# A change to a kernel

A Trainium2 kernel in raw Bass. Each change is traced through the code before it is run; then its result is given, and at the end why.

## The inputs

From the reference program:

~~~python
kernel_name = 'mk_cond_resid_d2_seqx_r4_3ade89'
~~~

The reference program's inputs, by name, type and shape:

~~~text
x: float32 [128, 64, 1024]
cond_128: float32 [128, 128]
fside_S_0: float32 [64]
L0_cond_weight: float32 [64, 16, 9]
L0_cond_c_weight: float32 [64, 128]
L1_cond_W0: float32 [128, 128]
L1_cond_b0: float32 [128]
L1_cond_W1: float32 [128, 128]
L1_cond_b1: float32 [128]
L1_cond_W2: float32 [128, 8]
L1_cond_b2: float32 [8]
L1_cond_weight: float32 [8, 64, 64, 1]
L1_cond_bias_k: float32 [8, 64]
~~~

## The kernel

This version passes the check below.

~~~python
from contextlib import ExitStack
import numpy as np
import concourse.bass as bass
from concourse import mybir
F32 = mybir.dt.float32
ALU = mybir.AluOpType
ACT = mybir.ActivationFunctionType
AX = mybir.AxisListType
P = 128
NS, C, L = 128, 64, 1024
G, TAPS, PAD = 4, 9, 4
CG = C // G
KQ = 2
CC = CG // KQ
PH = 4
NT = 3
S = 8
NU = NS // S
PR = S // 2
NP = NS // 2
H = L // 2
Q = H // 2
NJ = Q // PH
KE = 8
D = 128
XW = H + 2 * PAD
BANK = 512
RT = 4
RO = 4
CH = C // (RT * RO)
CK = 80
MLP_PARTS = {"condt": NS, "w0": D, "w1": D, "w2": KE, "b0": 1, "b1": 1, "fside": 1, "cw": C, "b2": KE}
MLP_COLS = sum(MLP_PARTS.values())
SHARE_PARTS = {"eye": P, "turn": RO, "same": CG, "parity": 2, "pairs": NP}
SHARE_COLS = sum(SHARE_PARTS.values())
def build(nc, x, conv_w, mlp, share, const_w, mix_w, out):
    ctx = ExitStack()
    with ctx:
        def sb(name, shape, dt=F32):
            return ctx.enter_context(nc.sbuf_tensor(name, shape, dt))
        def ps(name, shape):
            return ctx.enter_context(nc.psum_tensor(name, shape, F32))
        def sem(name):
            return ctx.enter_context(nc.semaphore(name))
        xin = [sb(f"xin{i}", [P, CC, XW]) for i in range(2)]
        xph = [[sb(f"xph{i}{c}", [P, G, S // 2, NJ + 2, 2]) for c in range(2)] for i in range(2)]
        ycol = sb("ycol", [P, 2, S // 2, NJ // 16, PH, G, 8])
        ynat = [sb(f"ynat{i}", [P, 2, PH, 2, S // 2, NJ]) for i in range(2)]
        zout = sb("zout", [P, PR, L])
        mixt = sb("mixt", [P, C, NS])
        mixv = [sb(f"mixv{i}", [P, S, C]) for i in range(2)]
        wraw = sb("wraw", [P, NT * G + 1, C])
        wsum = wraw[:, 0:NT * G].rearrange("p (b g) c -> p b g c", b=NT)
        mlps = sb("mlps", [P, MLP_COLS])
        cut = dict(zip(MLP_PARTS, np.cumsum([0, *MLP_PARTS.values()])))
        condt, w0s, w1s, w2s, b0s, b1s, fsides, cws, b2s = (mlps[:, cut[n]:cut[n] + MLP_PARTS[n]] for n in MLP_PARTS)
        shares = sb("shares", [P, SHARE_COLS])
        at = dict(zip(SHARE_PARTS, np.cumsum([0, *SHARE_PARTS.values()])))
        eye, turn, same, parity, pairs = (shares[:, at[n]:at[n] + SHARE_PARTS[n]] for n in SHARE_PARTS)
        ones = sb("ones", [1, P])
        warm = sb("warm", [P, 1])
        negmax, esum, erec = sb("negmax", [P, 1]), sb("esum", [P, 1]), sb("erec", [P, 1])
        expv = sb("expv", [P, KE])
        att = sb("att", [P, RT * RO, KE])
        beta = sb("beta", [CK, NS])
        gsides = sb("gsides", [P, 2, C])
        gam = sb("gam", [P, NP])
        gamu = [sb(f"gamu{i}", [P, PR]) for i in range(2)]
        gprod = zout[:, 0, 0:KE * C].rearrange("p (e c) -> p e c", e=KE)
        attt = zout[:, 0, KE * C:].rearrange("p (o b) -> p o b", o=RO)
        mixw = zout[:, 1, 0:CH * C].rearrange("p (a c) -> p a c", a=CH)
        consts = zout[0:CK, 1, 2 * CH * C:]
        h1, h2 = zout[:, 2, 0:NS], zout[:, 2, NS:2 * NS]
        still = zout[:, 3, 0:BANK]
        yps = ps("yps", [P, G * BANK])
        zps = ps("zps", [P, 4 * BANK])
        gps = zps[:, 2 * BANK:3 * BANK]
        sps = zps[:, 3 * BANK:4 * BANK]
        x_in = [sem(f"x_in{i}") for i in range(2)]
        x_first = sem("x_first")
        z_out = [sem(f"z_out{o}") for o in range(PR)]
        mlp_in, share_in, const_in, w_in, mix_in = (
            sem(n) for n in ("mlp_in", "share_in", "const_in", "w_in", "mix_in"))
        zeroed, stilled, oned = sem("zeroed"), sem("stilled"), sem("oned")
        margins = sem("margins")
        turned = sem("turned")
        conv_begun, conv_done = sem("conv_begun"), sem("conv_done")
        ycol_made = sem("ycol_made")
        ynat_made = sem("ynat_made")
        mixv_made = sem("mixv_made")
        gam_mm = sem("gam_mm")
        gam_made = sem("gam_made")
        mix_begun, mix_done = sem("mix_begun"), sem("mix_done")
        z_made = sem("z_made")
        z_act, z_dve = sem("z_act"), sem("z_dve")
        last_conv, last_cols, last_nat, last_mixes = (
            sem(n) for n in ("last_conv", "last_cols", "last_nat", "last_mixes"))
        w_sum = sem("w_sum")
        mm = sem("mm")
        act_mlp = sem("act_mlp")
        soft = sem("soft")
        beta_mm = sem("beta_mm")
        beta_made = sem("beta_made")
        const_eye = sem("const_eye")
        mix_eye = sem("mix_eye")
        const_mm = sem("const_mm")
        const_out = sem("const_out")
        const_sum = sem("const_sum")
        gam_cut = sem("gam_cut")
        agg_mm = sem("agg_mm")
        agg_out = sem("agg_out")
        def x_block(u, k, t, at, n):
            return x.rearrange("(u t s) (g k c) l -> u t k (s g) c l", t=2, s=S // 2, k=KQ, c=CC)[
                bass.ds(u, 1), t, k][:, :, :, at:at + n].rearrange("u q c l -> (u q) c l")
        def x_places(slot, i, k, t, at, n):
            first = C * i + 32 * k + t
            return xin[slot][first:C * i + 32 * k + 32:2][:, :, at - H * i + PAD:at - H * i + PAD + n]
        x_from, x_to = (0, H - PAD), (H + PAD, L)
        x_cut = [i * H + Q + PAD for i in range(2)]
        def x_piece(slot, u, i, k, t, part=None):
            at, to = ((x_from[i], x_to[i]) if part is None else
                      ((x_from[i], x_cut[i]), (x_cut[i], x_to[i]))[part])
            return x_places(slot, i, k, t, at, to - at), x_block(u, k, t, at, to - at)
        def z_rows(u, o):
            return out.rearrange("(b s) c l -> b (s c) l", s=2)[bass.ds(PR * u + o, 1)].rearrange("b p l -> (b p) l")
        last_pairs = (0, 2, 1, 3)
        def y_last(g):
            return yps[:, 2 * BANK * (g % 2):2 * BANK * (g % 2) + 2 * BANK].rearrange(
                "p (i h f) -> p h i f", i=2, h=2)[:, 0]
        def z_last(o):
            return (yps, zps)[o % 2][:, 2 * BANK * (o // 2):2 * BANK * (o // 2) + 2 * BANK].rearrange(
                "p (c f) -> p c f", c=2)
        def out_last(o):
            return xin[0].rearrange("p c l -> p (c l)")[:, L * o:L * o + L]
        block = ctx.enter_context(nc.Block())
        @block.sync
        def _(sp):
            def load(u, slot):
                if not (isinstance(u, int) and u < 2):
                    sp.wait_ge(turned, 2 * u - 2)
                for k in range(KQ):
                    for t in range(2):
                        sp.dma_start(*x_piece(slot, u, 0, k, t)).then_inc(x_in[slot], 16)
            def store(u, o):
                sp.wait_ge(z_made, 8 * u + 2 * o + 2)
                sp.dma_start(z_rows(u, o), zout[:, o]).then_inc(z_out[o], 16)
            sp.dma_start(mlps[:], mlp).then_inc(mlp_in, 16)
            for k in range(KQ):
                for t in range(2):
                    sp.dma_start(*x_piece(0, 0, 0, k, t, 0)).then_inc(x_first, 16)
            sp.dma_start(shares[:], share).then_inc(share_in, 16)
            for k in range(KQ):
                for t in range(2):
                    sp.dma_start(*x_piece(0, 0, 0, k, t, 1)).then_inc(x_in[0], 16)
            sp.dma_start(wraw[:], conv_w).then_inc(w_in, 16)
            sp.dma_start(consts, const_w).then_inc(const_in, 16)
            load(1, 1)
            load(2, 0)
            load(3, 1)
            for u in range(2):
                store(u, 0)
                store(u, 1)
                load(u + 4, u % 2)
                store(u, 2)
                store(u, 3)
            with sp.Fori(3, NU // 2) as i:
                for c in range(2):
                    store(2 * i + c - 4, 0)
                    store(2 * i + c - 4, 1)
                    load(2 * i + c, c)
                    store(2 * i + c - 4, 2)
                    store(2 * i + c - 4, 3)
            for u in range(NU - 4, NU - 1):
                for o in range(PR):
                    store(u, o)
            for n, o in enumerate(last_pairs):
                sp.wait_ge(z_act, n + 1)
                sp.wait_ge(z_dve, n + 1)
                sp.dma_start(z_rows(NU - 1, o), out_last(o)).then_inc(z_out[o], 16)
            for o in range(PR):
                sp.wait_ge(z_out[o], 16 * NU)
        @block.gpsimd
        def _(pool):
            def matrices(u, slot):
                if not (isinstance(u, int) and u < 2):
                    pool.wait_ge(z_made, 8 * u - 8)
                if isinstance(u, int) and u == 0:
                    pool.wait_ge(agg_out, 4 * CH)
                nc.gpsimd.tensor_copy(mixv[slot][:], mixt[:, :, bass.ds(S * u, S)].rearrange("p c b -> p b c")
                                      ).then_inc(mixv_made, 1)
                if isinstance(u, int) and u == 0:
                    pool.wait_ge(gam_made, 1)
                nc.gpsimd.tensor_copy(gamu[slot][:], gam[:, bass.ds(PR * u, PR)]).then_inc(gam_cut, 1)
            nc.gpsimd.memset(still, 0.0).then_inc(stilled, 1)
            nc.gpsimd.memset(warm[:], 0.0).then_inc(zeroed, 1)
            nc.gpsimd.memset(ones[:], 1.0).then_inc(oned, 1)
            pool.wait_ge(soft, 2)
            nc.gpsimd.tensor_scalar(att[:], expv[:].unsqueeze(1).broadcast_to([P, RT * RO, KE]),
                                    erec[:], None, ALU.mult).then_inc(soft, 1)
            pool.wait_ge(share_in, 16)
            pool.wait_ge(mix_in, 16)
            for a in range(CH):
                own = mixw[:, a].rearrange("p (h g c) -> p h g c", h=2, g=G)[:, :, a]
                nc.gpsimd.tensor_tensor(own, own, same.rearrange("p (h c) -> p h c", h=2), ALU.add).then_inc(mix_eye, 1)
            pool.wait_ge(w_in, 16)
            nc.gpsimd.tensor_tensor(wsum[:, 1], wsum[:, 1], wraw[:, NT * G:].broadcast_to([P, G, C]),
                                    ALU.add).then_inc(w_sum, 1)
            pool.wait_ge(const_in, 16)
            experts = consts[0:C].rearrange("p (e c) -> p e c", e=KE)
            nc.gpsimd.tensor_tensor(experts, experts, eye[0:C, 0:C].unsqueeze(1).broadcast_to([C, KE, C]),
                                    ALU.add).then_inc(const_eye, 1)
            pool.wait_ge(const_out, 1)
            pool.wait_ge(soft, 2)
            nc.gpsimd.tensor_tensor(gprod, gprod, expv[:].unsqueeze(2).broadcast_to([P, KE, C]),
                                    ALU.mult).then_inc(const_sum, 1)
            for k, n in enumerate((4, 2, 1)):
                pool.wait_ge(const_sum, k + 1)
                nc.gpsimd.tensor_tensor(gprod[:, 0:n], gprod[:, 0:n], gprod[:, n:2 * n], ALU.add).then_inc(const_sum, 1)
            pool.wait_ge(const_sum, 4)
            for k in range(2):
                nc.gpsimd.tensor_scalar(gsides[:, k], gprod[:, 0], erec[:], parity[:, k:k + 1],
                                        ALU.mult, ALU.mult).then_inc(const_sum, 1)
            matrices(0, 0)
            matrices(1, 1)
            with pool.Fori(1, NU // 2) as i:
                for c in range(2):
                    matrices(2 * i + c, c)
        @block.scalar
        def _(act):
            def load(u, slot):
                if not (isinstance(u, int) and u < 2):
                    act.wait_ge(turned, 2 * u - 2)
                for k in range(KQ):
                    for t in range(2):
                        act.dma_start(*x_piece(slot, u, 1, k, t)).then_inc(x_in[slot], 16)
            def evacuate(u, slot, o):
                if o == 0:
                    act.wait_ge(gam_cut, u + 1)
                act.wait_ge(mix_done, 4 * u + o + 1)
                if not (isinstance(u, int) and u < 1):
                    act.wait_ge(z_out[o], 16 * u)
                for c in range(2):
                    at = 2 * BANK * (o % 2) + BANK * c
                    nc.scalar.activation(
                        zout[:, o].rearrange("p (i c j q) -> p c i j q", i=2, c=2, q=PH)[:, c],
                        zps[:, at:at + BANK].rearrange("p (q i j) -> p i j q", q=PH, i=2),
                        ACT.Identity, bias=gamu[slot][:, o:o + 1]).then_inc(z_made, 1)
            def gather(a, i):
                act.wait_ge(agg_mm, 8 * a + 4 * i + 4)
                for d in range(2):
                    at = RT * RO * (2 * a + d) + 2 * RO * i
                    for h in range(2):
                        nc.scalar.activation(mixt[C * h:C * h + C, at:at + 2 * RO].rearrange("p c b -> p (c b)"),
                                             zps[C * d:C * d + C, 2 * BANK * i:2 * BANK * i + 2 * BANK],
                                             ACT.Copy).then_inc(agg_out, 1)
            for k in range(KQ):
                for t in range(2):
                    act.dma_start(*x_piece(0, 0, 1, k, t, 0)).then_inc(x_first, 16)
            act.wait_ge(zeroed, 1)
            nc.scalar.activation(warm[:], warm[:], ACT.Gelu)
            for t in range(2):
                act.dma_start(*x_piece(0, 0, 1, 0, t, 1)).then_inc(x_in[0], 16)
            act.wait_ge(mlp_in, 16)
            act.wait_ge(mm, 1)
            nc.scalar.activation(h1, sps[:, 0:NS], ACT.Gelu, bias=b0s).then_inc(act_mlp, 1)
            for t in range(2):
                act.dma_start(*x_piece(0, 0, 1, 1, t, 1)).then_inc(x_in[0], 16)
            act.wait_ge(mm, 2)
            nc.scalar.activation(h2, sps[:, NS:2 * NS], ACT.Gelu, bias=b1s).then_inc(act_mlp, 1)
            act.wait_ge(soft, 1)
            nc.scalar.activation(expv[:], sps[:, 2 * NS:2 * NS + KE], ACT.Exp, bias=negmax[:],
                                 accum_out=esum[:]).then_inc(act_mlp, 1)
            act.dma_start(mixw, mix_w).then_inc(mix_in, 16)
            act.wait_ge(beta_mm, 1)
            nc.scalar.activation(beta[0:C], gps[0:C, 0:NS], ACT.Identity, bias=fsides[0:C]).then_inc(beta_made, 1)
            load(1, 1)
            gather(0, 0)
            gather(0, 1)
            load(2, 0)
            gather(1, 0)
            gather(1, 1)
            act.wait_ge(const_mm, 1)
            nc.scalar.activation(gprod.rearrange("p e c -> p (e c)"), gps, ACT.Copy).then_inc(const_out, 1)
            act.wait_ge(gam_mm, 1)
            nc.scalar.activation(gam[:], gps[:, 0:NP], ACT.Copy).then_inc(gam_made, 1)
            for o in range(PR):
                evacuate(0, 0, o)
                if o % 2 == 1:
                    load(3 + o // 2, 1 - o // 2)
            for o in range(PR):
                evacuate(1, 1, o)
                if o == 1:
                    load(5, 1)
            with act.Fori(3, NU // 2) as i:
                for c in range(2):
                    for o in range(PR):
                        evacuate(2 * i + c - 4, c, o)
                        if o == 1:
                            load(2 * i + c, c)
            for u in range(NU - 4, NU - 1):
                for o in range(PR):
                    evacuate(u, u % 2, o)
            act.wait_ge(gam_cut, NU)
            act.wait_ge(turned, 2 * NU - 2)
            for n, o in enumerate(last_pairs):
                act.wait_ge(last_mixes, n + 1)
                nc.scalar.activation(
                    out_last(o).rearrange("p (i c j q) -> p c i j q", i=2, c=2, q=PH)[:, 0],
                    z_last(o)[:, 0].rearrange("p (q i j) -> p i j q", q=PH, i=2),
                    ACT.Identity, bias=gamu[1][:, o:o + 1]).then_inc(z_act, 1)
        @block.vector
        def _(dve):
            def phases(u, slot, c):
                if isinstance(u, int) and u == 0:
                    if c == 0:
                        dve.wait_ge(margins, 4)
                        dve.wait_ge(x_first, 128)
                    else:
                        dve.wait_ge(x_in[0], 128)
                else:
                    if c == 0:
                        dve.wait_ge(x_in[slot], 64 * u + 128 - 64 * slot)
                    if not (isinstance(u, int) and u < 2):
                        dve.wait_ge(conv_done, 4 * u - 4)
                nc.vector.transpose(
                    xph[slot][c][:].rearrange("q g s j t -> q j s g t"),
                    xin[slot][:, :, Q * c:Q * c + Q + 2 * PH].rearrange("q c (j p) -> q j c p", p=PH)).then_inc(turned, 1)
            def y_columns(u, g):
                dve.wait_ge(conv_done, 4 * u + g + 1)
                if g == 0 and not (isinstance(u, int) and u < 1):
                    dve.wait_ge(ynat_made, 2 * u)
                nc.vector.transpose(
                    ycol[:, :, :, :, :, g].rearrange("p i s j q c -> p (i s j) q c"),
                    yps[:, 2 * BANK * (g % 2):2 * BANK * (g % 2) + 2 * BANK].rearrange(
                        "p (n j t) -> p n t j", j=16, t=2)).then_inc(ycol_made, 1)
            def y_natural(u, slot, i):
                if i == 0:
                    dve.wait_ge(ycol_made, 4 * u + 4)
                    if not (isinstance(u, int) and u < 2):
                        dve.wait_ge(mix_done, 4 * u - 4)
                nc.vector.transpose(
                    ynat[slot][:, :, :, i].rearrange("p t q s (j l) -> p (s j) q t l", l=16),
                    ycol[:, i].rearrange("p s j q g c -> p (s j q g c)")).then_inc(ynat_made, 1)
            for i in range(2):
                nc.vector.memset(xin[i][0:C, :, 0:PAD], 0.0).then_inc(margins, 1)
                nc.vector.memset(xin[i][C:P, :, H + PAD:], 0.0).then_inc(margins, 1)
            nc.vector.memset(beta[C:CK], 1.0).then_inc(beta_made, 1)
            dve.wait_ge(mm, 3)
            nc.vector.tensor_reduce(negmax[:], sps[:, 2 * NS:2 * NS + KE], AX.X, ALU.max, negate=True).then_inc(soft, 1)
            dve.wait_ge(act_mlp, 3)
            nc.vector.reciprocal(erec[:], esum[:]).then_inc(soft, 1)
            phases(0, 0, 0)
            dve.wait_ge(mm, 4)
            nc.vector.tensor_tensor(attt, sps[:, 0:NS].unsqueeze(1).broadcast_to([P, RO, NS]),
                                    turn.unsqueeze(2).broadcast_to([P, RO, NS]), ALU.mult).then_inc(soft, 1)
            phases(0, 0, 1)
            y_columns(0, 0)
            y_columns(0, 1)
            phases(1, 1, 0)
            y_columns(0, 2)
            phases(1, 1, 1)
            y_columns(0, 3)
            y_natural(0, 0, 0)
            y_natural(0, 0, 1)
            def step(u, slot, more=True):
                for g in range(G):
                    y_columns(u, g)
                    if more and g < 2:
                        phases(u + 1, 1 - slot, g)
                for i in range(2):
                    y_natural(u, slot, i)
            for u in range(1, 3):
                step(u, u % 2)
            with dve.Fori(2, NU // 2) as i:
                for c in range(2):
                    step(2 * i - 1 + c, 1 - c)
            y_columns(NU - 1, 0)
            y_columns(NU - 1, 1)
            dve.wait_ge(ycol_made, 4 * NU - 2)
            dve.wait_ge(mix_done, 4 * NU - 8)
            for sh in range(2):
                for g in (2, 3):
                    dve.wait_ge(last_conv, 2 * sh + g - 1)
                    for i in range(2):
                        nc.vector.transpose(
                            ycol[:, i, 2 * sh:2 * sh + 2, :, :, g].rearrange("p s j q c -> p (s j) q c"),
                            y_last(g)[:, i].rearrange("p (n j t) -> p n t j", j=16, t=2)).then_inc(last_cols, 1)
                dve.wait_ge(last_cols, 4 * sh + 4)
                for i in range(2):
                    nc.vector.transpose(
                        ynat[1][:, :, :, i, 2 * sh:2 * sh + 2].rearrange("p t q s (j l) -> p (s j) q t l", l=16),
                        ycol[:, i, 2 * sh:2 * sh + 2].rearrange("p s j q g c -> p (s j q g c)")).then_inc(last_nat, 1)
            dve.wait_ge(gam_cut, NU)
            for n, o in enumerate(last_pairs):
                dve.wait_ge(last_mixes, n + 1)
                nc.vector.tensor_scalar(
                    out_last(o).rearrange("p (i c j q) -> p c i j q", i=2, c=2, q=PH)[:, 1],
                    z_last(o)[:, 1].rearrange("p (q i j) -> p i j q", q=PH, i=2),
                    gamu[1][:, o:o + 1], None, ALU.add).then_inc(z_dve, 1)
        @block.tensor
        def _(pe):
            def aggregate(a):
                for r in range(RT):
                    if a > 0 and r % 2 == 0:
                        pe.wait_ge(agg_out, 8 * a - 4 + 2 * r)
                    for d in range(2):
                        nc.tensor.matmul(zps[C * d:C * d + C, BANK * r:BANK * r + BANK],
                                         mixw[32 * r:32 * r + 32, 2 * a + d],
                                         attt[32 * r:32 * r + 32].rearrange("p o b -> p (o b)"),
                                         start=True, stop=True).then_inc(agg_mm, 1)
            def conv(u, slot, g, between=()):
                if g == 0:
                    pe.wait_ge(turned, 2 * u + 2)
                if not (isinstance(u, int) and u < 1 and g < 2):
                    pe.wait_ge(ycol_made, 4 * u + g - 1)
                pe.sem_inc(conv_begun, 1)
                for b in range(NT):
                    for i in range(2):
                        rows = slice(C * i, C * i + C)
                        for c in range(2):
                            at = 2 * BANK * (g % 2) + BANK * i
                            last = nc.tensor.matmul(
                                yps[C * c:C * c + C, at:at + BANK].rearrange("p (s f) -> p s f", s=S // 2),
                                wsum[rows, b, g],
                                xph[slot][c][rows, g, :, b:b + NJ].rearrange("p s j t -> p s (j t)"),
                                start=b == 0, stop=b == NT - 1)
                    if b == NT - 1:
                        last.then_inc(conv_done, 1)
                    if b < len(between) and between[b]:
                        between[b]()
            def mix(u, slot, o):
                if o == 0:
                    pe.wait_ge(ynat_made, 2 * u + 2)
                    pe.wait_ge(mixv_made, u + 1)
                if not (isinstance(u, int) and u < 1 and o < 2):
                    pe.wait_ge(z_made, 8 * u + 2 * o - 2)
                pe.sem_inc(mix_begun, 1)
                for c in range(2):
                    rows = slice(C * c, C * c + C)
                    at = 2 * BANK * (o % 2) + BANK * c
                    for s in range(2):
                        last = nc.tensor.matmul(
                            zps[C * s:C * s + C, at:at + BANK].rearrange("p (n j) -> p n j", j=NJ), mixv[slot][rows, 2 * o + s],
                            ynat[slot][rows, o // 2, :, :, 2 * (o % 2) + s].rearrange("p q i j -> p (q i) j"),
                            start=True, stop=True)
                last.then_inc(mix_done, 1)
            def conv_last(sh, g):
                if sh == 0:
                    pe.wait_ge(ycol_made, 4 * NU - 5 + g)
                else:
                    pe.wait_ge(last_cols, 2 * g - 2)
                for b in range(NT):
                    for i in range(2):
                        rows = slice(C * i, C * i + C)
                        for c in range(2):
                            last = nc.tensor.matmul(
                                y_last(g)[C * c:C * c + C, i].rearrange("p (s f) -> p s f", s=2),
                                wsum[rows, b, g],
                                xph[1][c][rows, g, 2 * sh:2 * sh + 2, b:b + NJ].rearrange("p s j t -> p s (j t)"),
                                start=b == 0, stop=b == NT - 1)
                last.then_inc(last_conv, 1)
            def mix_last(o):
                for c in range(2):
                    rows = slice(C * c, C * c + C)
                    for s in range(2):
                        last = nc.tensor.matmul(
                            z_last(o)[C * s:C * s + C, c].rearrange("p (n j) -> p n j", j=NJ), mixv[1][rows, 2 * o + s],
                            ynat[1][rows, o // 2, :, :, 2 * (o % 2) + s].rearrange("p q i j -> p (q i) j"),
                            start=True, stop=True)
                last.then_inc(last_mixes, 1)
            def step(u, slot):
                conv(u, slot, 0)
                conv(u, slot, 1)
                mix(u - 1, 1 - slot, 0)
                mix(u - 1, 1 - slot, 1)
                conv(u, slot, 2)
                conv(u, slot, 3)
                mix(u - 1, 1 - slot, 2)
                mix(u - 1, 1 - slot, 3)
            def keep_on(n):
                for _ in range(n):
                    nc.tensor.matmul(yps[:, 3 * BANK:3 * BANK + BANK // 2], still[:, 0:P], still[:, 0:BANK // 2],
                                     start=True, stop=True)
            def first_aggregate():
                pe.wait_ge(soft, 4)
                pe.wait_ge(beta_made, 2)
                pe.wait_ge(mix_eye, 2)
                pe.wait_ge(w_sum, 1)
                aggregate(0)
            def second_aggregate():
                pe.wait_ge(mix_eye, 4)
                aggregate(1)
            def output_constants():
                pe.wait_ge(const_eye, 1)
                pe.wait_ge(agg_out, 4 * CH)
                nc.tensor.matmul(gps, beta[:], consts, start=True, stop=True).then_inc(const_mm, 1)
            def pair_constants():
                pe.wait_ge(const_out, 1)
                pe.wait_ge(const_sum, 6)
                nc.tensor.matmul(gps[:, 0:NP], gsides[:].rearrange("p s c -> p (s c)"), pairs,
                                 start=True, stop=True).then_inc(gam_mm, 1)
            pe.wait_ge(stilled, 1)
            keep_on(4)
            pe.wait_ge(mlp_in, 16)
            nc.tensor.matmul(sps[:, 0:NS], w0s, condt, start=True, stop=True).then_inc(mm, 1)
            nc.tensor.matmul(gps[0:C, 0:NS], cws, condt, start=True, stop=True).then_inc(beta_mm, 1)
            pe.wait_ge(act_mlp, 1)
            nc.tensor.matmul(sps[:, NS:2 * NS], w1s, h1, start=True, stop=True).then_inc(mm, 1)
            pe.wait_ge(oned, 1)
            pe.wait_ge(act_mlp, 2)
            nc.tensor.matmul(sps[:, 2 * NS:2 * NS + KE], h2, w2s, start=True, stop=False)
            nc.tensor.matmul(sps[:, 2 * NS:2 * NS + KE], ones[:], b2s[0:1], start=False, stop=True).then_inc(mm, 1)
            pe.wait_ge(share_in, 16)
            pe.wait_ge(soft, 3)
            nc.tensor.matmul(sps[:, 0:NS], att[:].rearrange("p o e -> p (o e)"), eye,
                             start=True, stop=True).then_inc(mm, 1)
            pe.wait_ge(turned, 1)
            keep_on(6)
            pe.wait_ge(w_in, 16)
            conv(0, 0, 0, (first_aggregate,))
            conv(0, 0, 1, (None, None, second_aggregate))
            conv(0, 0, 2)
            conv(0, 0, 3, (None, None, output_constants))
            conv(1, 1, 0)
            conv(1, 1, 1, (None, None, pair_constants))
            mix(0, 0, 0)
            pe.wait_ge(gam_made, 1)
            mix(0, 0, 1)
            conv(1, 1, 2)
            conv(1, 1, 3)
            mix(0, 0, 2)
            mix(0, 0, 3)
            step(2, 0)
            with pe.Fori(2, NU // 2) as i:
                for c in range(2):
                    step(2 * i - 1 + c, 1 - c)
            conv(NU - 1, 1, 0)
            conv(NU - 1, 1, 1)
            mix(NU - 2, 0, 0)
            mix(NU - 2, 0, 1)
            for sh in range(2):
                conv_last(sh, 2)
                conv_last(sh, 3)
            mix(NU - 2, 0, 2)
            mix(NU - 2, 0, 3)
            pe.wait_ge(mixv_made, NU)
            pe.wait_ge(last_cols, 8)
            for o in last_pairs:
                pe.wait_ge(last_nat, 2 * (o % 2) + 2)
                if o % 2 == 1:
                    pe.wait_ge(z_made, 8 * NU - 10 + 2 * (o // 2))
                mix_last(o)
_p = np.arange(P)
K_CH = _p // 8 % 4 * CG + _p // 32 % 2 * 8 + _p % 8
def constants():
    c_in, phase_in = _p // PH % CG, _p % PH
    m = np.arange(C)
    c_out, phase_out = m // 32 * 8 + m % 8, m // 8 % PH
    residual = (c_in[:, None] == c_out) & (phase_in[:, None] == phase_out)
    parity = np.arange(NS)[:, None] % 2 == np.arange(2)
    pairs = np.arange(NS)[:, None] // 2 == np.arange(NP)
    turn = _p[:, None] // KE % RO == np.arange(RO)
    same = _p[:, None] // KE == np.arange(CG)
    return residual.astype(np.float32)[:, None], parity, pairs, turn, same
def conv_places(w):
    w = w.reshape(G, 2, 8, CG, TAPS).transpose(3, 0, 1, 2, 4)
    at = np.zeros((2, CG, PH, NT, G, 2, PH, 8), w.dtype)
    for b in range(NT):
        for p in range(PH):
            for q in range(PH):
                if 0 <= PH * b + p - q < TAPS:
                    at[:, :, p, b, :, :, q, :] = w[..., PH * b + p - q]
    return at.reshape(P, NT * G, C)
def side_by_side(parts, values):
    v, at = np.zeros((P, sum(parts.values())), np.float32), 0
    for name, n in parts.items():
        v[:len(values[name]), at:at + n] = values[name]
        at += n
    return v
def kernel(**inputs):
    import concourse.bacc as bacc
    from concourse.bass_utils import run_bass_kernel_spmd
    a = {n: np.asarray(v) for n, v in inputs.items()}
    residual, parity, pairs, turn, same = constants()
    mix_w = a["L1_cond_weight"].reshape(KE, CH, RT, RO, C).transpose(2, 3, 0, 1, 4).reshape(P, CH, C)[:, :, K_CH[:C]]
    const_w = np.zeros((CK, KE * C), np.float32)
    const_w[:C] = a["L1_cond_weight"].reshape(KE * C, C).T
    const_w[C] = a["L1_cond_bias_k"].reshape(-1)
    mlp = side_by_side(MLP_PARTS, {
        "condt": a["cond_128"].T, "w0": a["L1_cond_W0"], "w1": a["L1_cond_W1"], "w2": a["L1_cond_W2"],
        "b0": a["L1_cond_b0"][:, None], "b1": a["L1_cond_b1"][:, None], "fside": a["fside_S_0"][:, None],
        "cw": a["L0_cond_c_weight"].T, "b2": a["L1_cond_b2"][None]})
    share = side_by_side(SHARE_PARTS, {"eye": np.eye(P), "turn": turn, "same": same, "parity": parity, "pairs": pairs})
    arrays = {
        "x": a["x"], "conv_w": np.concatenate([conv_places(a["L0_cond_weight"]), residual], 1), "mlp": mlp,
        "share": share, "const_w": const_w, "mix_w": mix_w,
    }
    arrays = {f"in_{n}": np.ascontiguousarray(v) for n, v in arrays.items()}
    nc = bacc.Bacc("TRN2", target_bir_lowering=False, num_devices=1)
    args = [nc.dram_tensor(n, v.shape, mybir.dt.from_np(v.dtype), kind="ExternalInput").ap() for n, v in arrays.items()]
    args.append(nc.dram_tensor("out", (NS, C, L), F32, kind="ExternalOutput").ap())
    build(nc, *args)
    r = run_bass_kernel_spmd(nc, [arrays], core_ids=[0])
    return r.results[0]["out"]
~~~

## The check

Each version is built for the chip and then run in the instruction-level simulator with its race detector on. The run must end, and the outputs must be finite and agree with the reference within bounds. A version can fail by a data race, a semaphore race, a deadlock, NaN or inf, wrong values, a read of memory that it has not written, or a refusal by the build. The simulator fills memory that was never written with NaN and refuses most reads of bytes that still belong to an earlier tile.

## Change 1, to the kernel above

~~~diff
--- before.py
+++ after.py
@@ -47,7 +47,7 @@
         ycol = sb("ycol", [P, 2, S // 2, NJ // 16, PH, G, 8])
         ynat = [sb(f"ynat{i}", [P, 2, PH, 2, S // 2, NJ]) for i in range(2)]
         zout = sb("zout", [P, PR, L])
-        mixt = sb("mixt", [P, C, NS])
+        mixt = sb("mixt", [P, CH // 2, RT * RO, NS])
         mixv = [sb(f"mixv{i}", [P, S, C]) for i in range(2)]
         wraw = sb("wraw", [P, NT * G + 1, C])
         wsum = wraw[:, 0:NT * G].rearrange("p (b g) c -> p b g c", b=NT)
@@ -87,7 +87,7 @@
         conv_begun, conv_done = sem("conv_begun"), sem("conv_done")
         ycol_made = sem("ycol_made")
         ynat_made = sem("ynat_made")
-        mixv_made = sem("mixv_made")
+        mixv_made, mixv_crossed = sem("mixv_made"), sem("mixv_crossed")
         gam_mm = sem("gam_mm")
         gam_made = sem("gam_made")
         mix_begun, mix_done = sem("mix_begun"), sem("mix_done")
@@ -132,6 +132,10 @@
                 "p (c f) -> p c f", c=2)
         def out_last(o):
             return xin[0].rearrange("p c l -> p (c l)")[:, L * o:L * o + L]
+        def mix_places(slot, h, d):
+            return mixv[slot][C * h:C * h + C].rearrange("p b (a d c) -> p d b a c", a=CH // 2, d=2)[:, d]
+        def mix_values(u, d):
+            return mixt[C * d:C * d + C, :, :, bass.ds(S * u, S)].rearrange("p a c b -> p b a c")
         block = ctx.enter_context(nc.Block())
         @block.sync
         def _(sp):
@@ -185,9 +189,9 @@
                 if not (isinstance(u, int) and u < 2):
                     pool.wait_ge(z_made, 8 * u - 8)
                 if isinstance(u, int) and u == 0:
-                    pool.wait_ge(agg_out, 4 * CH)
-                nc.gpsimd.tensor_copy(mixv[slot][:], mixt[:, :, bass.ds(S * u, S)].rearrange("p c b -> p b c")
-                                      ).then_inc(mixv_made, 1)
+                    pool.wait_ge(agg_out, CH)
+                for h in range(2):
+                    nc.gpsimd.tensor_copy(mix_places(slot, h, h), mix_values(u, h)).then_inc(mixv_made, 1)
                 if isinstance(u, int) and u == 0:
                     pool.wait_ge(gam_made, 1)
                 nc.gpsimd.tensor_copy(gamu[slot][:], gam[:, bass.ds(PR * u, PR)]).then_inc(gam_cut, 1)
@@ -245,14 +249,14 @@
                         zout[:, o].rearrange("p (i c j q) -> p c i j q", i=2, c=2, q=PH)[:, c],
                         zps[:, at:at + BANK].rearrange("p (q i j) -> p i j q", q=PH, i=2),
                         ACT.Identity, bias=gamu[slot][:, o:o + 1]).then_inc(z_made, 1)
+            def cross(u, slot):
+                for h in range(2):
+                    nc.scalar.activation(mix_places(slot, h, 1 - h), mix_values(u, 1 - h),
+                                         ACT.Copy).then_inc(mixv_crossed, 1)
             def gather(a, i):
                 act.wait_ge(agg_mm, 8 * a + 4 * i + 4)
-                for d in range(2):
-                    at = RT * RO * (2 * a + d) + 2 * RO * i
-                    for h in range(2):
-                        nc.scalar.activation(mixt[C * h:C * h + C, at:at + 2 * RO].rearrange("p c b -> p (c b)"),
-                                             zps[C * d:C * d + C, 2 * BANK * i:2 * BANK * i + 2 * BANK],
-                                             ACT.Copy).then_inc(agg_out, 1)
+                nc.scalar.activation(mixt[:, a, 2 * RO * i:2 * RO * i + 2 * RO].rearrange("p c b -> p (c b)"),
+                                     zps[:, 2 * BANK * i:2 * BANK * i + 2 * BANK], ACT.Copy).then_inc(agg_out, 1)
             for k in range(KQ):
                 for t in range(2):
                     act.dma_start(*x_piece(0, 0, 1, k, t, 0)).then_inc(x_first, 16)
@@ -276,11 +280,14 @@
             load(1, 1)
             gather(0, 0)
             gather(0, 1)
-            load(2, 0)
             gather(1, 0)
             gather(1, 1)
             act.wait_ge(const_mm, 1)
             nc.scalar.activation(gprod.rearrange("p e c -> p (e c)"), gps, ACT.Copy).then_inc(const_out, 1)
+            act.wait_ge(agg_out, CH)
+            cross(0, 0)
+            cross(1, 1)
+            load(2, 0)
             act.wait_ge(gam_mm, 1)
             nc.scalar.activation(gam[:], gps[:, 0:NP], ACT.Copy).then_inc(gam_made, 1)
             for o in range(PR):
@@ -291,15 +298,19 @@
                 evacuate(1, 1, o)
                 if o == 1:
                     load(5, 1)
+                    cross(2, 0)
             with act.Fori(3, NU // 2) as i:
                 for c in range(2):
                     for o in range(PR):
                         evacuate(2 * i + c - 4, c, o)
                         if o == 1:
                             load(2 * i + c, c)
+                            cross(2 * i + c - 3, 1 - c)
             for u in range(NU - 4, NU - 1):
                 for o in range(PR):
                     evacuate(u, u % 2, o)
+                    if o == 1:
+                        cross(u + 1, 1 - u % 2)
             act.wait_ge(gam_cut, NU)
             act.wait_ge(turned, 2 * NU - 2)
             for n, o in enumerate(last_pairs):
@@ -402,7 +413,7 @@
             def aggregate(a):
                 for r in range(RT):
                     if a > 0 and r % 2 == 0:
-                        pe.wait_ge(agg_out, 8 * a - 4 + 2 * r)
+                        pe.wait_ge(agg_out, 2 * a - 1 + r // 2)
                     for d in range(2):
                         nc.tensor.matmul(zps[C * d:C * d + C, BANK * r:BANK * r + BANK],
                                          mixw[32 * r:32 * r + 32, 2 * a + d],
@@ -431,7 +442,8 @@
             def mix(u, slot, o):
                 if o == 0:
                     pe.wait_ge(ynat_made, 2 * u + 2)
-                    pe.wait_ge(mixv_made, u + 1)
+                    pe.wait_ge(mixv_made, 2 * u + 2)
+                    pe.wait_ge(mixv_crossed, 2 * u + 2)
                 if not (isinstance(u, int) and u < 1 and o < 2):
                     pe.wait_ge(z_made, 8 * u + 2 * o - 2)
                 pe.sem_inc(mix_begun, 1)
@@ -492,7 +504,7 @@
                 aggregate(1)
             def output_constants():
                 pe.wait_ge(const_eye, 1)
-                pe.wait_ge(agg_out, 4 * CH)
+                pe.wait_ge(agg_out, CH)
                 nc.tensor.matmul(gps, beta[:], consts, start=True, stop=True).then_inc(const_mm, 1)
             def pair_constants():
                 pe.wait_ge(const_out, 1)
@@ -518,11 +530,11 @@
             keep_on(6)
             pe.wait_ge(w_in, 16)
             conv(0, 0, 0, (first_aggregate,))
-            conv(0, 0, 1, (None, None, second_aggregate))
-            conv(0, 0, 2)
-            conv(0, 0, 3, (None, None, output_constants))
-            conv(1, 1, 0)
-            conv(1, 1, 1, (None, None, pair_constants))
+            conv(0, 0, 1, (second_aggregate,))
+            conv(0, 0, 2, (output_constants,))
+            conv(0, 0, 3)
+            conv(1, 1, 0, (None, None, pair_constants))
+            conv(1, 1, 1)
             mix(0, 0, 0)
             pe.wait_ge(gam_made, 1)
             mix(0, 0, 1)
@@ -543,7 +555,8 @@
                 conv_last(sh, 3)
             mix(NU - 2, 0, 2)
             mix(NU - 2, 0, 3)
-            pe.wait_ge(mixv_made, NU)
+            pe.wait_ge(mixv_made, 2 * NU)
+            pe.wait_ge(mixv_crossed, 2 * NU)
             pe.wait_ge(last_cols, 8)
             for o in last_pairs:
                 pe.wait_ge(last_nat, 2 * (o % 2) + 2)
~~~

### Trace

1. The hunks in order.
- `mixt` goes from [P, 64, 128] to [P, 2, 16, 128] (CH = 64/16 = 4).
- New semaphore `mixv_crossed`.
- New views `mix_places` (into `mixv`) and `mix_values` (out of `mixt`).
- Pool `matrices`: `agg_out` wait 16 becomes 4; one copy becomes two, so `mixv_made` gains 2 per unit.
- ScalarE: new `cross`, two copies into `mixv`; `gather` becomes one copy over 128 partitions, `agg_out` +1.
- ScalarE prologue: `load(2, 0)` moves later, behind `cross(0, 0)` and `cross(1, 1)`.
- `cross(2, 0)`, `cross(2*i+c-3, 1-c)` and `cross(u+1, 1-u%2)` are added after `evacuate(.., o == 1)`.
- PE: waits in `aggregate`, `mix`, `output_constants` and the tail change; three of the prologue callbacks move earlier.

2. Layout. `aggregate(a)` writes `zps[C*d:C*d+C, bank r]` from `mixw[.., 2*a+d]`, with free dim (o, b) = 4×128. Old `gather` put half d at channel 16(2a+d)+8i+..., on both partition halves. New `gather` writes `mixt[:, a, 8i:8i+8]`, 8×128 = 1024 elements, from two banks of 512, so partition half d holds block 2a+d. `mix_places` splits the channel as `(a d c)` = 32a+16d+c, equal to 16(2a+d)+c. Both views have shape [64, 8, 2, 16]. Pool fills (h, d=h) and ScalarE fills (h, d=1-h), so all four pieces of `mixv[slot]` are written with the old values. The two gathers per a and two values of a cover all of `mixt`.

3. Operand legality. Pool copies stay on their own partitions, SBUF to SBUF. `cross` reads partitions starting at 64 and writes those starting at 0, and the reverse; both starts are quadrant starts and dim 0 steps one row. The old `gather` already moved partitions on ScalarE with d ≠ h, from PSUM. The patterns have three free dims. Inside `act.Fori` the source offset `bass.ds(S*u, S)` comes from a register; whether the builder takes this on an activation is not in the printed lines, and the Trainium skill does not forbid it. SBUF use shrinks by 16 KiB per partition.

4. `agg_out`. Increments: gather(0,0)=1, (0,1)=2, (1,0)=3, (1,1)=4, all from ScalarE, whose queue is strict FIFO per the Trainium skill, "PSUM — Partial Sum Buffer". `aggregate(1)`: r=0 waits for 2-1+0 = 1 before rewriting banks 0-1, which gather(0,0) read; r=2 waits for 2 before banks 2-3, read by gather(0,1). `output_constants` writes `gps` (bank 2) after `agg_out >= 4`. Pool waits for 4 at u=0. ScalarE's own read of `mixt` is guarded by `act.wait_ge(agg_out, CH)`. Every wait is reachable and covers its access.

5. Coverage of `cross`. Prologue: units 0, 1, 2. Loop i=3: c=0 gives cross(3, 1), c=1 gives cross(4, 0); i=7: cross(11, 1), cross(12, 0). Tail u=12, 13, 14: cross(13, 1), (14, 0), (15, 1). Sixteen calls, slot = unit % 2, total 32 = 2·NU. Pool also reaches 32. `mix(u, .., 0)` waits for 2u+2 on both.

6. Does `cross(u+1)` overwrite `mixv` while PE still reads it? cross(2, 0) writes slot 0, last read by mix(0, 0, 0..3). It follows evacuate(1, 1, 1), which holds `act.wait_ge(mix_done, 4*1+1+1)` = 6; evacuate(0, 0, 3) already waited for 4, the completion of the last matmul of unit 0. Matmuls complete in program order. In general cross(u+1) follows `mix_done >= 4u+2`, and unit u-1 ends at 4u. For u=14: wait 58, unit 13 ends at 56. Closed by that wait. Pool and ScalarE write disjoint column ranges of the same partitions of SBUF.

7. Semaphore ordering. `mixv_crossed` has one incrementing engine. Can ScalarE run past the waited value ambiguously? The wait for 2 can be passed with cross(1, 1) also done, but the first two increments are always cross(0, 0). `mixv_made` likewise comes only from Pool: value 2u+2 is the second copy of unit u, and a Pool instruction completes only when all eight cores are done, each core working its queue in order.

8. Prologue cycles. PE order: conv(0,0,0) with aggregate(0), conv(0,0,1) with aggregate(1) after b=0, conv(0,0,2) waits `ycol_made >= 1`, then `output_constants` needs `const_eye` and `agg_out >= 4`. ScalarE: load(1,1) has no wait, four gathers need `agg_mm` 4, 8, 12, 16, then `const_mm`. Pool gives `const_eye` before its `const_out` wait. conv(0,0,3) needs `ycol_made >= 2`. conv(1,1,0) needs `turned >= 4` and `ycol_made >= 3`: DVE phases(1,1,0) needs `x_in[1] >= 128` (loads of unit 1, issued), y_columns(0,2) needs `conv_done >= 3`. `pair_constants` needs `const_out` and `const_sum >= 6`, both independent of later PE work. ScalarE's crosses need nothing further, load(2,0) needs `turned >= 2`, already met. Pool's `gam_made` wait follows its two copies. No cycle.

9. Steady-state cycles. mix(u+1, 0) needs cross(u+1), which needs evacuate(u, 1) and the load before it. load(u+4) waits for `turned >= 2u+6`, that is phases(u+2, .., 1). DVE issues it in step(u+1) after y_columns(u+1, 1), needing `conv_done >= 4(u+1)+2` and `4(u+2)-4`, plus `x_in` of unit u+2, loaded earlier. PE step(u+1) runs conv(u+1, 0), conv(u+1, 1) before mix(u), so all come before mix(u+1, 0) in step(u+2). For cross(2, 0): load(5, 1) waits `turned >= 8`, phases(3, .., 1), in DVE step(2), after conv(2, 0, 1). mix(2) is in step(3). Earlier load(4, 0) waits `turned >= 6`, from DVE step(1). The chain ends without looping back.

10. Moved `load(2, 0)`. It keeps `turned >= 2`, so `xin[0]` is free. `x_in[0]` waits: 128 for unit 0, 256 for unit 2. Unit 0's 128 is waited in phases(0,0,1), which precedes `turned` = 2, so unit 2 increments cannot fill it.

11. PSUM with callbacks moved. Aggregates write `zps` while a conv group is open in `yps`; separate banks, so the written-bits of the conv groups are untouched. aggregate(0) keeps `soft >= 4` and `beta_made >= 2`, covering reads of `sps` and `gps`. `pair_constants` rewrites `gps` after `const_out >= 1`. mix(0,0,0) writes banks 0-1, last read by gather(1,0); PE already waited for `agg_out >= 4`. mix(0,0,1) writes banks 2-3 after `gam_made`. conv(1,1,1) now carries no callback and needs `ycol_made >= 4`, given by y_columns(0,3).

12. `zout` aliases. evacuate(0, 0, 0) overwrites `gprod` and `attt`; it waits for `gam_cut >= 1`, after Pool's use of `gprod`, and `mix_done >= 1`, after the aggregates. `mixw` and `consts` in `zout[:, 1]` are read by matmuls that precede mix(0,0,1). These orders survive the move.

13. Weighing. No step produced a fault. The riskiest new access is `cross` rewriting `mixv[slot]` under PE's reads, closed by `act.wait_ge(mix_done, 4 * u + o + 1)` in the preceding `evacuate`. The remaining doubt is the register-offset four-dim activation source in the loop, which the printed lines do not settle. The forecast is a pass.

Verdict before the run: it passes the check (chance of passing: 85 in 100).

### Result

The version failed with a data race.

~~~text
RaceCondition: Serialization hazard (Pool instruction with Q7 core 4 reading SBUF partitions 64-79 then Pool instruction with Q7 core 0 reading SBUF partitions 64-79): the earlier instruction is Pool instruction #21 and engine Pool is only synchronized with Pool instructions through #19 when the current instruction issues; two Q7 cores both reading, or both writing, the same 16 SBUF partitions at the same time can corrupt data and hang the Pool engine (seen on trn2 hardware). Make the Pool engine wait for the earlier instruction's completion before it issues the current one.
Earlier instruction:
I-321 :  PL TensorScalarPtr out=[dt.float32@gsides_set+64:[[128, 128], [1, 64]]] in=[dt.float32@zout_set:[[4096, 128], [1, 64]], dt.float32@erec_set:[[1, 128], [1, 1]], dt.float32@shares_set+149:[[214, 128], [1, 1]]] op0=AluOpType.mult reverse0=False op1=AluOpType.mult reverse1=False apply_transpose=False is_tensor_scalar_addr=False is_scalar_tensor_tensor=False is_tensor_tensor_scan=False negate_second_output=False  update:S[const_sum]++1
Current instruction:
I-324 :  PL TensorCopy out=[dt.float32@mixv0_set+32784:[[512, 64], [32, 16], [1, 16]]] in=[dt.float32@mixt_set+262144:[[4096, 64], [1, 8], [128, 32]]]  update:S[mixv_made]++1
~~~

## Trying a fix

The message pairs Pool #21, the second `gsides` product (I-321, all 128 partitions, so core 4 reads 64-79), with I-324, the h=1 `tensor_copy` into `mixv[0]`. That copy starts at partition 64; Pool cores are counted from the operand's start, so its core 0 reads 64-79. Pool's last own wait, `pool.wait_ge(const_sum, 4)`, covers only #19, so both cores may read at once. The split into halves in `matrices` set this off; step 7 watched only counts. The slip recurs twice per unit: each h=1 copy against the full-width `gamu` copy behind it, and against the previous unit's `gamu` copy before it. This repair makes Pool wait at both changes. The half copies stay, because their columns differ by half.

~~~diff
--- before.py
+++ after.py
@@ -192,7 +192,13 @@
                     pool.wait_ge(agg_out, CH)
                 for h in range(2):
+                    if h == 1:
+                        if isinstance(u, int) and u == 0:
+                            pool.wait_ge(const_sum, 6)
+                        else:
+                            pool.wait_ge(gam_cut, u)
                     nc.gpsimd.tensor_copy(mix_places(slot, h, h), mix_values(u, h)).then_inc(mixv_made, 1)
                 if isinstance(u, int) and u == 0:
                     pool.wait_ge(gam_made, 1)
+                pool.wait_ge(mixv_made, 2 * u + 2)
                 nc.gpsimd.tensor_copy(gamu[slot][:], gam[:, bass.ds(PR * u, PR)]).then_inc(gam_cut, 1)
             nc.gpsimd.memset(still, 0.0).then_inc(stilled, 1)
~~~

`const_sum >= 6` covers both `gsides` products before the first h=1 copy; `gam_cut >= u` covers the previous unit's `gamu` copy, and `mixv_made >= 2u+2` covers both halves before the next one. All counts come from earlier Pool instructions, so no cycle arises. The h=0 copies keep each core on its own partitions. The remaining risk is a later fault that this stop hid, perhaps in the ScalarE crossings; a pass is likely. Chance of passing: 86 in 100.

The patched version passed the check.

The pass confirms that the hazard is gone in the simulator's check; the patched version was not run on a chip. The patch cures the fault and keeps the halves and ScalarE's crossings. It gives up the overlap on Pool before the h = 1 copy and before `gamu`. What changes at these two places is the start partition, from 0 to 64 and back, not always the width: the h = 0 and h = 1 copies are equally wide. Unit 0 has no earlier `gamu` copy, and there the `gsides` products are the earlier instructions. No run tested either wait alone. The printed Pool code shows no other operand that starts away from partition 0.

## Why change 1 failed

The rule comes from the message: two Q7 cores must not both read, or both write, the same 16 partitions at once, even in different tensors. The Trainium skill, "GPSIMD Engine Reference", agrees that consecutive Pool instructions are no barrier between cores. In the original kernel every Pool operand started at partition 0, so each core kept its slice. The message reports corruption and hangs on trn2 hardware.

The trace in hindsight. Step 3 stopped short at "Pool copies stay on their own partitions, SBUF to SBUF." It is true that source and destination share partitions. The step did not ask whether this also keeps each core on its usual slice. `C * h:C * h + C` with h = 1 gives the first Pool operand in this kernel that starts at partition 64; `consts[0:C]` starts at 0.

No step set the new copies against their Pool neighbours. Step 4 noted "Pool waits for 4 at u=0" only as cover for `mixt`. Step 7 used in-order cores only for the semaphore count, and order within each core does not order two cores against each other.

Step 13 therefore named the wrong riskiest access. The counts in steps 4 to 6 hold on recount.

To carry over. When a change moves the start partition of a GpSimd operand, work out which core serves which 16 partitions in that instruction and in the Pool instructions before and after it. Where two of them let different cores both read, or both write, the same 16 partitions, check that Pool waits for the completion of the earlier one before issuing the later one. A wait on another engine's semaphore that is not itself ordered after the earlier instruction's completion does not provide this.
